# A change to a kernel

A Trainium2 kernel in raw Bass for eight cores. Each change is traced through the code before it is run; then its result is given, and at the end why.

## The inputs

From the reference program:

~~~python
kernel_name = 'mk_conv_attn_hybrid_d2_conv_nchw96_83e6d9'
~~~

The reference program's inputs, by name, type and shape, before any split over the cores:

~~~text
x: float32 [8, 96, 56, 56]
L0_conv_w_qkv: float32 [288, 96]
L0_conv_b_qkv: float32 [288]
L0_conv_w_dm: float32 [49, 64, 7, 7]
L0_conv_b_dm: float32 [49]
L0_conv_bias_table: float32 [49, 3]
L0_conv_w_proj: float32 [96, 96]
L0_conv_b_proj: float32 [96]
L1_attn_Wqkv: float32 [96, 288]
L1_attn_bqkv: float32 [288]
L1_attn_Wff: float32 [96, 96]
L1_attn_bff: float32 [96]
L1_ffn_W1: float32 [384, 96]
L1_ffn_b1: float32 [384]
L1_ffn_W2: float32 [96, 384]
L1_ffn_b2: float32 [96]
~~~

## The kernel

This version passes the check below. Parts that the changes do not touch are left out, as marked.

~~~python
import concourse.bass as bass
from concourse import mybir
from contextlib import ExitStack
F32, F32R, BF16 = mybir.dt.float32, mybir.dt.float32r, mybir.dt.bfloat16
F16, F8 = mybir.dt.float16, mybir.dt.float8e5
ALU = mybir.AluOpType
ACT = mybir.ActivationFunctionType
AX = mybir.AxisListType
CORES = 8
C, H, W = 96, 56, 56
N = H * W
NH, HD, WIN = 3, 32, 7
NO = WIN * WIN
PAD = WIN // 2
HP, WP = H + 2 * PAD, W + 2 * PAD
CA = C + 1
ROWS2 = H // 2
ROWP = HP // 2
NP = 7
TILES = 15
PN = ROWP * TILES
XN = HP * TILES
MN = ROWS2 * (W // 4)
YT = 4
ZERO, HALF, TWO, MTWO, ONE, MONE, INF = range(NP)
# ... lines 26 to 34 stand in the diff
KDVE = (MTWO, MONE, INF)
KACT = (ZERO, HALF, TWO, ONE)
LAST_EV = 8
LAST_LG = 3
T = 4
# ... lines 40 to 42 left out
T = 4
QW = T + WIN - 1
NQ = QW * QW
NB1 = W // T
NB = NB1 * NB1
HB = NB // 2
UNITS = NH * 4
SEG, LEAD = 131, 30
NCH = 7
CP = N // NCH
CB = NB // NCH
SR = CP // W + 2 * PAD
VR = 6
QUADS = NB // 4
ZG = 4
ZSUB = [(0, 2), (2, 4), (4, 6), (6, 7)]
STRIPS = 5
PT = CP // 4
# ... lines 61 to 64 left out
AV = (("value_sum", 0, 0), ("windows", 0, 2), ("windows", 0, 3), ("project", 1), ("tok_split", 2),
      ("value_sum", 0, 1), ("tok_n", 2), ("residual", 1), ("windows", -1, 0), ("value_sum", 0, 2), ("tok_t", 1),
      ("value_sum", 0, 3), ("windows", -1, 1), ("gram", 2))
ONCE = {0: [("soft_max", UNITS - 2)], 1: [("soft_exp", UNITS - 2)], 2: [("probs", UNITS - 2)],
        3: [("soft_max", UNITS - 1)], 4: [("soft_exp", UNITS - 1), ("strip", 5)], 6: [("probs", UNITS - 1)],
        8: [("strip", 6)]}
SLOT = (("ln2_n", 1), ("attn", 0), ("hidden", 2, 0), ("ln2", 0), ("q_bf16", 1), ("hidden", 2, 1),
        ("hidden", 2, 2), ("ffn_out", 3), ("xq", 1), ("ffn_bias", 3))
# ... lines 73 to 87 stand in the diff
            out.append(("conv", h, k, 0))
# ... lines 89 to 108 stand in the diff
                out.append(("prep", prep))
                prep += 1
            if h == NH - 1 and k == 6:
                out.append(("windows", 0))
# ... lines 113 to 126 stand in the diff
                    out.append((what, t, *m))
    out.append(("gram_sum",))
    out += [("chain", c) for c in range(CHAIN)]
    for k in range(NCH + 3):
        for what, behind, *m in SLOT:
            if what == "attn":
# ... lines 133 to 137 left out
def build(nc, x_d, w_qkv, b_qkv, w_dm, b_dm, table, w_proj, b_proj, wqkv1, bqkv1, wff, bff,
          w1, b1, w2, b2, out_d):
    ctx = ExitStack()
    with ctx:
        def sb(name, shape, dt=F32):
            return ctx.enter_context(nc.sbuf_tensor(name, shape, dt))
# ... lines 144 to 155 stand in the diff
        hid_ps, y_ps = (PS[5], PS[4], PS[1]), PS[2]
        ident = sb("ident", [128, 128])
        identb = sb("identb", [128, 128], BF16)
        x1 = sb("x1", [C, N])
        xp = sb("xp", [CA, HP * WP])
        ws = sb("ws", [128, 1576])
        lg = sb("lg", [2 * NO, T, MN])
        ev = sb("ev", [2 * NO, 7, MN])
        ex = sb("ex", [HB, 2, 8, NO])
        exw = sb("exw", [HB, 4, T * (SEG + 1)])
        ah = sb("ah", [128, NB, NH * T * T], F16)
# ... lines 167 to 173 stand in the diff
        wpt = sb("wpt", [C, C])
        ph = sb("ph", [CA, NH, C])
        bo = sb("bo", [2 * NO, NH]); bdm = sb("bdm", [2 * NO, 1])
        bp = sb("bp", [C, 1])
        gmat = sb("gmat", [C, C])
# ... lines 179 to 187 left out
        with ExitStack() as conv_ctx:
            dx = conv_ctx.enter_context(nc.sbuf_tensor("dx", [128, 6, PN], F32))
            gx = conv_ctx.enter_context(nc.sbuf_tensor("gx", [128, 4, PN], F32))
            rx = conv_ctx.enter_context(nc.sbuf_tensor("rx", [128, 2, PN], F32))
            pl = conv_ctx.enter_context(nc.sbuf_tensor("pl", [128, NP, PN], F32))
# ... lines 193 to 222 left out
        s_b1q = ws[:, 1232:1233].bitcast(F8)[:, 0:FF]
        s_b2q = ws[0:C, 1233:1234].bitcast(F8)[:, 0:1]
        s_w1b = ws[:, 1240:1384].bitcast(BF16).rearrange("p (m c) -> p m c", m=FF)
        s_w2b = ws[0:C, 1384:1576].bitcast(BF16)
# ... lines 227 to 252 stand in the diff
         attn_mm, t1_ok, t1_t, q8_ok, qb_ok, xq_t, xq_ok,
         hid_mm, h16_ok, h16b_ok, h16c_ok, h8_ok, y_mm, y16_ok, y16b_ok, o_ok, out_ok0, out_ok1) = \
            [S[n] for n in names.split()]
        out_ok, x_in = (out_ok0, out_ok1), (x_in0, x_in1)
        N_CONST_GN, N_CONST_QK, N_CONST, N_WIN, N_ALL = 3, 9, 15, 17, 20
        xp_v = xp[:, :].rearrange("p (r c) -> p r c", c=WP)
        x1_rows = x1[:, :].rearrange("p (r c) -> p r c", c=W)
        XN_ROWS = ((0, 32), (32, H))
# ... lines 261 to 277 stand in the diff
            flat = exw[:, slot * 2 + vy, 0:T * (SEG + 1)]
            return flat.rearrange("p (x s) -> p x s", s=SEG + 1)[:, :, LEAD:LEAD + WIN * QW]\
                .rearrange("p x (i j) -> p x i j", j=QW)[:, :, :, 0:WIN]
        def unit(g):
            return g // 2 % 2, g // 4, g % 2
        def lt_bank(g):
            return PS[6] if g % 2 and g < UNITS - 2 else PS[3]
# ... lines 285 to 287 left out
        def probs_v(t, g, vy):
            half, h, a = unit(g)
            n0 = h * T * T + (2 * a + vy) * T
# ... lines 291 to 299 left out
        def run(stages):
            for what, *a in ORDER:
                if what in stages:
                    stages[what](*a)
        block = ctx.enter_context(nc.Block())
        @block.sync
        def _(e):
# ... lines 307 to 315 left out
            for dst, src in (
# ... lines 317 to 326 left out
                e.dma_start(dst, src, allow_slow_non_contiguous=True).then_inc(w_in, 16)
# ... lines 328 to 334 left out
        def _(e):
            made = [0]
            def const(ins):
                ins.then_inc(const_ok, 1)
                made[0] += 1
                e.wait_ge(const_ok, made[0])
# ... lines 341 to 350 left out
            const(e.affine_select(out=ident[:, :], in_=ident[:, :], compare_op=ALU.not_equal, fill=1.0, base=0,
                                  pattern=[[-1, 128]], channel_multiplier=1))
            const(e.memset(mhalf[:, :], -0.5))
            e.memset(xp[:, 0:PAD * WP + PAD], 0.0)
            e.memset(xp[:, (HP - PAD) * WP - PAD:HP * WP], 0.0)
            const(e.memset(bass.AP(xp, PAD * WP + PAD + W, [[HP * WP, CA], [WP, H - 1], [1, 2 * PAD]]), 0.0))
# ... lines 357 to 372 stand in the diff
                    const(e.memset(vh[:, :, :, CA:128], 0.0))
                    const(e.memset(vl[:, :, :, CA:128], 0.0))
                    assert made[0] == N_WIN
                elif 1 < t < STRIPS:
                    e.wait_ge(conv_ok, NP * NH)
                elif t >= STRIPS:
                    e.wait_ge(win_ok, 7 * (t - STRIPS + 1))
                src = bass.AP(xp, 2 * T * t * WP, [[HP * WP, CA], [T, NB1], [WP, SR], [1, QW]])
                dst = strip_buf[t % STRIPS].rearrange("p (b y x) -> p b y x", y=SR, x=QW)
                e.tensor_copy(dst, src).then_inc(strip_ok, 1)
# ... lines 383 to 387 left out
            def rstd(n):
                e.wait_ge(mv_ok, n + 1)
                e.tensor_scalar(trs[:, n % 2, :], tmv[:, n % 2, :, 1], 1e-5, None, ALU.add).then_inc(eps_ok, 1)
                e.wait_ge(eps_ok, n + 1)
                e.tensor_tensor(trs[:, n % 2, :], trs[:, n % 2, :], mhalf[0:PT, :], ALU.pow).then_inc(trs_ok, 1)
# ... lines 393 to 396 left out
            def ffn_out(t):
# ... lines 398 to 400 left out
                e.tensor_tensor(xo[:, t % 2, :], x1[:, t * CP:(t + 1) * CP], y16, ALU.add).then_inc(o_ok, 1)
            run({"strip": strip_part, "tok_t": rstd, "tok_split": tok_split,
                 "ln2": lambda t: rstd(NCH + t), "ffn_out": ffn_out})
        @block.tensor
# ... lines 405 to 430 stand in the diff
                if h == 0:
# ... lines 432 to 439 stand in the diff
                                    xp_v[:, 2 * r0 + f:2 * r1:2, :], start=True, stop=True)
                last.then_inc(raw_mm, 1)
            def conv(h, k, part):
                gg = product(h, k)
                if part == 0:
# ... lines 445 to 457 stand in the diff
                        last = e.matmul(conv_bank(gg), wt[:, weight(k, part), y * 2 * NO:(y + 1) * 2 * NO], rhs,
                                        start=(part == 0 and y == 0 and term == 0),
                                        stop=(part == GROUPS[k] - 1 and y == YT - 1 and term == 2))
                if part == GROUPS[k] - 1:
                    last.then_inc(conv_ok, 1)
            def prep(n):
                b = prep_ps
                if n == 0:
                    e.wait_ge(w_in, 16 * NW)
                    e.wait_ge(const_ok, N_CONST)
# ... lines 468 to 485 left out
            def soft_max(g):
                e.wait_ge(lg_ok, LAST_LG * (g // 4 + 1))
                e.wait_ge(ev_free, len(KDVE) * (g // 4 + 1))
                if g == UNITS - 1:
                    e.wait_ge(al_ok, 2 * g)
                elif g >= 2:
                    e.wait_ge(al_ok, 2 * g - 2)
                for x in range(T):
                    last = e.transpose(lt_bank(g)[0:HB, x * 2 * NO:(x + 1) * 2 * NO], lg_v(g, x),
                                       ident[0:2 * NO, 0:2 * NO])
# ... lines 496 to 501 stand in the diff
                    o0 = LEAD - QW * (2 * (g % 2) + vy)
                    for px in range(T):
                        o = px * SEG + o0
                        last = e.transpose(probs_bank(g, vy)[0:NQ, px:T * (HB - 1) + px + 1:T],
                                           exw[:, g % 2 * 2 + vy, o:o + NQ], ident[0:HB, 0:HB])
                    last.then_inc(pt_ok, 1)
            def windows(q):
                t = q // 7
                if q % 7 == 0:
                    strip_wait(e, t)
# ... lines 512 to 520 stand in the diff
                    by, bx = (4 * q + b) // NB1 - 2 * t, (4 * q + b) % NB1
                    o = (bx * SR + T * by) * QW
                    last = e.transpose(win_ps[q % 3][0:NQ, b * CA:(b + 1) * CA],
                                       strip_buf[t % STRIPS][:, o:o + NQ], ident[0:CA, 0:CA])
                last.then_inc(win_ok, 1)
            def value_sum(zg):
# ... lines 527 to 529 left out
                e.wait_ge(al_ok, 2 * UNITS if 4 * q1 > HB else 2 * UNITS - 4)
# ... lines 531 to 534 left out
                for q in range(q0, q1):
                    for b in range(4):
                        blk = 4 * q + b
                        o = (blk - 4 * q0) * NH * T * T
                        for n, (a, v) in enumerate(((ah, vh), (al, vh), (ah, vl))):
                            last = e.matmul(z_ps[zg % 2][:, o:o + NH * T * T], v[:, q % VR, b, :],
                                            a[0:NQ, blk, :], start=(n == 0), stop=(n == 2))
# ... lines 542 to 548 stand in the diff
                    last = e.matmul(proj_ps[0:C, 0:CP], ph[:, h, :], zv[:, :, h * T * T:(h + 1) * T * T],
                                    start=(h == 0), stop=(h == NH - 1))
                last.then_inc(proj_ok, 1)
            def to_tokens(bank, t):
                for k in range(4):
                    last = e.transpose(bank[0:PT, k * C:(k + 1) * C],
                                       x1[:, t * CP + k * PT:t * CP + (k + 1) * PT], ident[0:C, 0:C])
                return last
            def tok_transpose(t):
                e.wait_ge(x1_ok, t + 1)
                e.wait_ge(tok_ok, t)
                e.wait_ge(al_ok, 2 * UNITS)
                to_tokens(tok1_ps, t).then_inc(tok_t, 1)
            def gram(t):
# ... lines 563 to 568 left out
                for k in range(4):
                    for n, (a, b) in enumerate(((0, 0), (0, 1), (1, 0))):
                        last = e.matmul(gram_ps[:, 0:CA], thl[:, t % 2, k, a, :], thl[:, t % 2, k, b, 0:CA],
                                        start=(t == 0 and k == 0 and n == 0),
                                        stop=(t == NCH - 1 and k == 3 and n == 2))
                last.then_inc(gram_ok, 1)
# ... lines 575 to 592 left out
            def xq_part(t):
                e.wait_ge(qb_ok, t + 1)
                for k in range(4):
                    last = e.transpose(token_ps[t % 2][0:C, k * PT // 2:(k + 1) * PT // 2].bitcast(BF16),
                                       qb[:, k, :], identb[0:PT, 0:PT])
                last.then_inc(xq_t, 1)
# ... lines 599 to 606 left out
            def ffn_out(t):
                e.wait_ge(h8_ok, FF * (t + 1))
                e.wait_ge(y16_ok, t)
                for m in range(FF):
                    last = e.matmul(y_ps[0:C, 0:CP], w2t[:, m, :], h8[:, t % 2, m, :],
                                    start=(m == 0), stop=(m == FF - 1))
                last.then_inc(y_mm, 1)
            run({"w": weights, "raw": raw, "conv": conv, "prep": prep, "soft_max": soft_max, "probs": probs, "windows": windows,
                 "value_sum": value_sum, "project": project, "tok_t": tok_transpose, "gram": gram, "chain": chain,
                 "attn": attn, "ln2": ln2, "xq": xq_part, "hidden": hidden, "ffn_out": ffn_out})
        @block.scalar
        def _(e):
            def copy(out, in_):
# ... lines 620 to 633 stand in the diff
                    scaled(wch[:, weight(k, grp), :], wt_bank(k, grp), GSCALE[k]).then_inc(wch_ok, 1)
            def raw(h, n):
# ... lines 636 to 642 stand in the diff
                    .then_inc(raw_ok, 1)
            def qk(h, k):
                gg = product(h, k)
                e.wait_ge(xf_ok, XF_OPS * h + XF_READY[k])
                if h:
                    e.wait_ge(conv_ok, gg - NP + 1)
                copy(qkh[:, k, :], pl[:, k, :]).then_inc(qk_hi, 1)
            def evac(h, k):
                if k in KACT:
                    e.wait_ge(conv_ok, product(h, k) + 1)
                    e.wait_ge(ev_ok, LAST_EV * h)
                    if k == ONE:
                        e.wait_ge(ev_free, len(KDVE) * h + 1)
                    slot = {ZERO: 0, HALF: 1, TWO: 2, ONE: 2}[k]
                    copy(ev[:, slot, :], conv_bank(product(h, k))).then_inc(ev_act, 1)
            def quantise():
                e.wait_ge(w_in, 16 * NW)
# ... lines 660 to 671 stand in the diff
                for vy in range(2):
                    e.wait_ge(pt_ok, 2 * g + vy + 1)
                    copy(probs_v(ah, g, vy), probs_ps(g, vy)).then_inc(ah_ok, 1)
            def windows(q):
                e.wait_ge(win_ok, q + 1)
                if q == 0:
                    e.wait_ge(const_ok, N_WIN)
                if q >= VR:
                    e.wait_ge(z_mm, group_of_quad(q - VR) + 1)
                copy(vh[:, q % VR, :, 0:CA], win_v(q)).then_inc(vh_ok, 1)
            def value_sum(zg):
# ... lines 683 to 686 left out
                n0, n1 = (4 * NH * T * T * b for b in ZSUB[sub])
                copy(z_sb[:, t % 2, n0:n1], z_ps[zg % 2][0:CA, 0:n1 - n0]).then_inc(z_ok, 1)
            def tok_split(t):
# ... lines 690 to 692 left out
                else:
                    e.wait_ge(const_ok, N_ALL)
                copy(thl[:, t % 2, :, 0, 0:CA], tok[:, t % 2, :, :]).then_inc(th_ok, 1)
            def gram(t):
                e.wait_ge(gram_ok, t + 1)
                copy(zx[0:CA, t * CP:(t + 1) * CP], tok_t_ps[0:CA, 0:CP]).then_inc(xt_t, 1)
            def q_bf16(t):
                e.wait_ge(q8_ok, t + 1)
                e.wait_ge(xq_t, t)
                copy(qb[:, :, :], q8[:, :, :]).then_inc(qb_ok, 1)
            def xq_part(t):
# ... lines 704 to 706 left out
                copy(xq[t % 2], token_ps[t % 2][0:C, 0:CP // 2].bitcast(BF16)).then_inc(xq_ok, 1)
            def hidden(t, m):
# ... lines 709 to 712 left out
                copy(h, hid_ps[m][:, 0:CP]).then_inc(h16_ok, 1)
                if m < FF - 1:
                    e.wait_ge(h16_ok, f + 1)
                    e.activation(h, h, ACT.Relu, bias=b1q[:, m:m + 1]).then_inc(h16b_ok, 1)
            def ffn_out(t):
# ... lines 718 to 729 stand in the diff
                last = e.bn_stats(gst[:, k, :], x1[:, k * CP:(k + 1) * CP])
            last.then_inc(gst_ok, 1)
# ... lines 732 to 745 stand in the diff
            e.wait_ge(wqk_pe, 1)
            e.tensor_scalar(wqk[0:C, :, 0:HD], PS[6][0:C, 0:C].rearrange("p (h o) -> p h o", h=NH), scale,
                            None, ALU.mult).then_inc(wqk_ok, 1)
            e.wait_ge(wqk_pe, 2)
            e.tensor_copy(wqk[0:C, :, HD:2 * HD], PS[7][0:C, 0:C].rearrange("p (h o) -> p h o", h=NH))\
             .then_inc(wqk_ok, 1)
            e.wait_ge(gn_rs, 1)
            for r0, r1 in XN_ROWS:
                e.tensor_scalar(xp_v[0:C, PAD + r0:PAD + r1, PAD:PAD + W], x1_rows[:, r0:r1, :], gdv[:, 0:1],
                                gdv[:, 3:4], ALU.subtract, ALU.mult).then_inc(xn_ok, 1)
            mixes = [0]
            def mixed(out, a, by, b):
                if mixes[0]:
                    e.wait_ge(comb_ok, mixes[0])
# ... lines 760 to 793 stand in the diff
                    n = weight(k, grp)
                    e.wait_ge(wch_ok, n + 1)
                    e.scalar_tensor_tensor(wcl[:, n, :], wt_bank(k, grp), GSCALE[k], wch[:, n, :].bitcast(F32),
                                           ALU.mult, ALU.subtract).then_inc(wcl_ok, 1)
            steps = [0]
            def stepped(out, a, by, b):
                if steps[0]:
                    e.wait_ge(xf_ok, steps[0])
                steps[0] += 1
                e.scalar_tensor_tensor(out, a, by, b, ALU.mult, ALU.add).then_inc(xf_ok, 1)
            def flat(t, a, b):
                return t[:, a:b, :].rearrange("p s n -> p (s n)")
            def transform(h, step):
# ... lines 807 to 816 stand in the diff
                    stepped(pl[:, MTWO, :], rx[:, 0, :], -2.0, rx[:, 1, :])
                elif step == 2:
                    stepped(flat(dx, 1, 4), flat(dx, 1, 4), -4.0, flat(dx, 3, 6))
                    stepped(flat(rx, 0, 2), flat(dx, 1, 3), -0.5, flat(dx, 2, 4))
                    stepped(pl[:, ONE, :], rx[:, 0, :], 1.0, rx[:, 1, :])
# ... lines 822 to 828 left out
            def bias():
                e.wait_ge(w_in, 16 * NW)
                e.tensor_scalar(bo[:, :], bo[:, :], bdm[:, 0:1], None, ALU.add).then_inc(bias_ok, 1)
            def quantise():
                e.wait_ge(w_in, 16 * NW)
# ... lines 834 to 856 left out
            def qk(h, k):
                e.wait_ge(qk_hi, product(h, k) + 1)
                e.tensor_tensor(qkl[:, k, :], pl[:, k, :], qkh[:, k, :].bitcast(F32), ALU.subtract).then_inc(qk_lo, 1)
            def evac(h, k):
# ... lines 861 to 866 left out
                n0, n1 = LAST_EV * h, len(KDVE) * h
                e.wait_ge(conv_ok, product(h, k) + 1)
                if k == MTWO:
                    e.wait_ge(ev_act, len(KACT) * h + 3)
                    e.tensor_tensor(c, e2, m, ALU.add).then_inc(ev_ok, 1)
                    e.tensor_tensor(d, e2, m, ALU.subtract).then_inc(ev_free, 1)
                    e.wait_ge(ev_ok, n0 + 1)
                    e.tensor_tensor(v0, c, eh, ALU.add).then_inc(ev_ok, 1)
                    e.wait_ge(ev_free, n1 + 1)
                    e.scalar_tensor_tensor(v1, d, 4.0, eh, ALU.mult, ALU.add).then_inc(ev_ok, 1)
                    e.wait_ge(ev_ok, n0 + 2)
                    e.tensor_tensor(v0, v0, e0, ALU.add).then_inc(ev_ok, 1)
                    e.scalar_tensor_tensor(c, c, 16.0, eh, ALU.mult, ALU.add).then_inc(ev_ok, 1)
                    e.wait_ge(ev_ok, n0 + 3)
                    e.scalar_tensor_tensor(d, d, 64.0, eh, ALU.mult, ALU.add).then_inc(ev_ok, 1)
                elif k == MONE:
                    e.wait_ge(ev_act, len(KACT) * h + 4)
                    e.wait_ge(bias_ok, 1)
                    e.wait_ge(ev_ok, n0 + 4)
# ... lines 886 to 891 stand in the diff
                    e.scalar_tensor_tensor(lg[:, 1, :], v1, 0.5, e1, ALU.mult, ALU.add).then_inc(lg_ok, 1)
                    e.scalar_tensor_tensor(lg[:, 2, :], c, 0.25, a, ALU.mult, ALU.add).then_inc(lg_ok, 1)
                    e.scalar_tensor_tensor(d, d, 0.125, e1, ALU.mult, ALU.add).then_inc(ev_ok, 1)
                else:
                    e.wait_ge(ev_ok, n0 + 8)
                    e.tensor_tensor(lg[:, 3, :], d, m, ALU.add).then_inc(ev_free, 1)
            def soft_max(g):
# ... lines 899 to 917 stand in the diff
                    e.tensor_tensor(probs_v(al, g, vy), probs_ps(g, vy), probs_v(ah, g, vy), ALU.subtract)\
                     .then_inc(al_ok, 1)
            def windows(q):
                e.wait_ge(vh_ok, q + 1)
                e.tensor_tensor(vl[:, q % VR, :, 0:CA], win_v(q), vh[:, q % VR, :, 0:CA], ALU.subtract)\
                 .then_inc(vl_ok, 1)
            def residual(t):
                e.wait_ge(proj_ok, t + 1)
                e.wait_ge(xb_ok, 1)
                for br in range(2):
# ... lines 928 to 930 left out
                    last = e.tensor_tensor(rows, pv, rows, ALU.add)
                last.then_inc(x1_ok, 1)
            def token_stats(n, bank):
                for k in range(4):
                    last = e.bn_stats(tst[:, n % 2, k, :], bank[0:PT, k * C:(k + 1) * C])
                last.then_inc(st_ok, 1)
                e.wait_ge(st_ok, n + 1)
                for k in range(4):
                    last = e.bn_aggr(tmv[:, n % 2, k, :], tst[:, n % 2, k, :])
                last.then_inc(mv_ok, 1)
            def normalise(n, bank, out, done, **kw):
                e.wait_ge(trs_ok, n + 1)
                for k in range(4):
                    last = e.tensor_scalar(out[:, k, 0:C], bank[0:PT, k * C:(k + 1) * C], tmv[:, n % 2, k, 0:1],
                                           trs[:, n % 2, k:k + 1], ALU.subtract, ALU.mult, **kw)
                last.then_inc(done, 1)
# ... lines 947 to 1002 left out
def kernel(**inputs):
# ... lines 1004 to 1008 left out
    for name in _INS:
# ... lines 1010 to 1013 left out
        args.append(nc.dram_tensor(f"in_{name}", shape, mybir.dt.from_np(a.dtype), kind="ExternalInput").ap())
    args.append(nc.dram_tensor("out_0", (1, C, H, W), F32, kind="ExternalOutput").ap())
# ... lines 1016 to 1018 left out
~~~

## The check

Each version is built for the chip and then run in the instruction-level simulator with its race detector on. The run must end, and the outputs must be finite and agree with the reference within bounds. A version can fail by a data race, a semaphore race, a deadlock, NaN or inf, wrong values, a read of memory that it has not written, or a refusal by the build. The simulator fills memory that was never written with NaN and refuses most reads of bytes that still belong to an earlier tile.

## Change 1, to the kernel above

~~~diff
--- before.py
+++ after.py
@@ -26,9 +26,10 @@
 GROUPS = (2, 2, 2, 2, 2, 2, 1)
 GSCALE = (-1.0 / 2, 32.0 / 45, 1.0 / 36, -1.0 / 60, -1.0 / 3, 1.0 / 9, 1.0)
 XF_OPS = 12
-XF_READY = (3, 2, 5, 6, 9, 10, 12)
+XF_READY = (6, 5, 8, 9, 12, 13, 15)
 XF_FREE = (2, 4, 6, 7)
-COMB_READY = {HALF: 5, TWO: 10, MTWO: 12, ONE: 17, MONE: 19}
+COMB_READY = {HALF: 4, TWO: 8, MTWO: 10, ONE: 14, MONE: 16}
+EXP_HEADS = 2
 RAW = ((0, 8), (8, 16), (16, 24), (24, 31))
 KH = 2 * HD
 WSLOTS = 8
@@ -73,15 +74,19 @@
 def group_of_quad(q):
     return q // 7 * ZG + (q % 7) // 2
 def order():
-    out = [("single", ZERO), ("w", ZERO)] + [("raw", 0, n) for n in range(4)] + [("comb", HALF), ("xf", 0, 0), ("qk", 0, 0)]
-    out += [("w", HALF), ("qk", 0, 1)]
-    early = {(0, 0): [("comb", TWO), ("xf", 0, 1)], (0, 1): [("comb", MTWO)], (0, 2): [("comb", ONE)],
-             (0, 3): [("comb", MONE)], (0, 5): [("xf", 1, 0)], (0, 6): [("xf", 1, 1)],
-             (1, 5): [("xf", 2, 1)]}
-    late = {(0, 1): [("xf", 0, 2)], (0, 2): [("xf", 0, 3), ("bias",), ("single", INF)], (0, 3): [("raw", 1, 0), ("raw", 1, 1)],
-            (0, 4): [("raw", 1, 2), ("raw", 1, 3)], (0, 6): [("xf", 1, 2)], (1, 0): [("xf", 1, 3)],
-            (1, 2): [("raw", 2, 0), ("raw", 2, 1)], (1, 3): [("raw", 2, 2), ("raw", 2, 3)], (1, 4): [("xf", 2, 0)],
-            (1, 6): [("xf", 2, 2)], (2, 0): [("xf", 2, 3)], (2, 4): [("strip", 0), ("strip", 1)]}
+    out = [("single",), ("comb", HALF), ("w", ZERO)] + [("raw", 0, n) for n in range(4)]
+    out += [("xf", 0, 0), ("qk", 0, 0), ("w", HALF), ("qk", 0, 1), ("comb", TWO)]
+    early = {(0, 0): [("xf", 0, 1)], (0, 1): [("xf", 0, 2)], (0, 2): [("xf", 0, 3)], (0, 5): [("xf", 1, 0)],
+             (1, 0): [("xf", 1, 1)], (1, 5): [("xf", 2, 0)], (2, 0): [("xf", 2, 1)]}
+    late = {(0, 0): [("comb", MTWO)], (0, 1): [("comb", ONE)], (0, 2): [("comb", MONE), ("bias",)],
+            (0, 3): [("raw", 1, 0), ("raw", 1, 1)], (0, 4): [("raw", 1, 2), ("raw", 1, 3)],
+            (1, 1): [("xf", 1, 2)], (1, 4): [("xf", 1, 3)], (2, 1): [("xf", 2, 2)], (2, 4): [("xf", 2, 3)],
+            (2, 5): [("strip", 0), ("strip", 1)]}
+    mid = {(1, 2): [("raw", 2, 0)], (1, 3): [("raw", 2, 2)]}
+    soft = {(1, 0): ("soft_max", 0), (1, 1): ("soft_exp", 0), (2, 0): ("soft_max", 1), (2, 1): ("soft_exp", 1),
+            (3, 0): ("soft_max", 2), (3, 1): ("soft_exp", 2), (4, 0): ("soft_exp", 3)}
+    soft2 = {(2, 0): ("probs", 0), (3, 0): ("probs", 1), (3, 1): ("soft_max", 3), (4, 0): ("probs", 2),
+             (4, 1): ("probs", 3)}
     prep = 0
     for h in range(NH):
         for k in range(NP):
@@ -89,20 +94,26 @@
             out += early.get((h, k), [])
             if h or k:
                 out.append(("evac", h - (k == 0), (k - 1) % NP))
-            if h and k < 4:
-                out.append(("soft_max", 4 * h - 4 + k))
-            if GROUPS[k] == 2:
-                out.append(("conv", h, k, 1))
+            for part in range(2):
+                if part and GROUPS[k] == 2:
+                    out += mid.get((h, k), [])
+                    out.append(("conv", h, k, 1))
+                for table in (soft, soft2):
+                    if h and (k, part) in table:
+                        what, u = table[k, part]
+                        out.append((what, 4 * h - 4 + u))
             ahead = NP * h + k + 2
             if h == 0 and k + 2 < NP:
                 out.append(("w", k + 2))
+            if ("xf", h, 3) in late.get((h, k), []) or ("xf", h, 2) in late.get((h, k), []):
+                out += late[h, k]
             if ahead < NP * NH:
                 out.append(("qk", *divmod(ahead, NP)))
-            out += late.get((h, k), [])
-            if h and k < 4:
-                out.append(("soft_exp", 4 * h - 4 + k))
-            if h and 1 <= k < 5:
-                out.append(("probs", 4 * h - 5 + k))
+            if ("xf", h, 3) not in late.get((h, k), []) and ("xf", h, 2) not in late.get((h, k), []):
+                out += late.get((h, k), [])
+            if (h, k) in mid:
+                what, hh, n = mid[h, k][0]
+                out.append((what, hh, n + 1))
             if h == 1 and k == 0:
                 out.append(("quantise",))
             elif h and prep < 11:
@@ -113,14 +124,14 @@
     out += [("evac", NH - 1, INF)]
     out += [("strip", t) for t in range(2, 5)]
     g = UNITS - 4
-    out += [("soft_max", g), ("soft_max", g + 1), ("windows", 1), ("soft_exp", g), ("probs", g), ("windows", 2), ("windows", 3),
-            ("soft_exp", g + 1), ("probs", g + 1)]
+    out += [("windows", 1), ("windows", 2), ("soft_max", g), ("soft_max", g + 1), ("windows", 3), ("soft_exp", g),
+            ("windows", 4), ("probs", g), ("soft_exp", g + 1), ("windows", 5), ("probs", g + 1)]
     for k in range(NCH + 2):
         for what, behind, *m in AV:
             t = k - behind
             if 0 <= t < NCH:
                 if what == "windows":
-                    out += [("windows", t * 7 + q) for q in range(*ZSUB[m[0]]) if t * 7 + q >= 4]
+                    out += [("windows", t * 7 + q) for q in range(*ZSUB[m[0]]) if t * 7 + q >= 6]
                 elif what == "value_sum":
                     out += [("value_sum", t * ZG + m[0])] + ONCE.get(t * ZG + m[0], [])
                 else:
@@ -144,12 +155,12 @@
         x_img = x_d.rearrange("b c h w -> (b c) (h w)")
         out_img = out_d.rearrange("b c h w -> (b c) (h w)")
         PS = [ctx.enter_context(nc.psum_tensor(f"bank{b}", [128, 512], F32)) for b in range(8)]
-        conv_ps = (PS[0], PS[1])
-        raw_ps = (PS[2], PS[5])
+        conv_ps = (PS[0], PS[1], PS[5])
+        raw_ps, gn_ps = (PS[2], PS[0], PS[1]), PS[5]
         wt_ps = (PS[3], PS[4])
         pt_ps = PS[4]
         prep_ps = PS[7]
-        win_ps, z_ps = (PS[2], PS[1], PS[0]), PS[6:8]
+        win_ps, z_ps = (PS[2], PS[0], PS[1]), PS[6:8]
         proj_ps, tok1_ps, gram_ps = PS[5], PS[3], PS[4]
         tok_t_ps = PS[5]
         token_ps, attn_ps = (PS[3], PS[0]), (PS[6], PS[7])
@@ -167,7 +178,7 @@
         al = sb("al", [128, NB, NH * T * T], F16)
         gst = sb("gst", [C, NCH, 6]); gmv = sb("gmv", [C, 2]); gdv = sb("gdv", [C, 4])
         tst = sb("tst", [PT, 2, 4, 6]); tmv = sb("tmv", [PT, 2, 4, 2]); trs = sb("trs", [PT, 2, 4])
-        mx = sb("mx", [HB, 2, 8]); sm = sb("sm", [HB, 2, 8]); rs = sb("rs", [HB, 8])
+        mx = sb("mx", [HB, 2, 8]); sm = sb("sm", [HB, 2, 8]); rs = sb("rs", [HB, 2, 8])
         mhalf = sb("mhalf", [128, 4])
         wqk = sb("wqk", [CA, NH, 2 * HD])
         wv = sb("wv", [C, CA])
@@ -227,26 +238,27 @@
         dm_n = KH * WIN
         s_ah = ah[:, :, :].rearrange("p b n -> p (b n)").bitcast(F32)
         s_raw = s_ah[0:NO, 0:dm_n * WIN]
-        s_mix = s_ah[:, dm_n * WIN:dm_n * WIN + 3 * KH * WIN].rearrange("p (k y c) -> p k y c", k=3, c=KH)
-        s_w = al[:, :, :].rearrange("p b n -> p (b n)").bitcast(F32)[:, 0:WSLOTS * KH * (WIN + 2)]
-        s_w = s_w.rearrange("p (k n) -> p k n", k=WSLOTS)
+        s_ring = s_ah[0:NO, 0:WSLOTS * KH * (WIN + 2)].rearrange("p (k n) -> p k n", k=WSLOTS)
+        s_tap = al[:, :, :].rearrange("p b n -> p (b n)").bitcast(F32)[0:NO, 0:WIN * KH * (WIN + 2)]
+        s_tap = s_tap.rearrange("p (k n) -> p k n", k=WIN)
+        s_mix = lg[0:NO, :, :].rearrange("p x n -> p (x n)")[:, 0:3 * dm_n].rearrange("p (k n) -> p k n", k=3)
         names = """
-         x_in0 x_in1 w_dm_in w_qk_in w_in const_ok dm_pad_ok wqk_pe wqk_ok wt_pe wch_ok wcl_ok one_ok comb_ok
+         x_in0 x_in1 w_dm_in w_qk_in w_in const_ok dm_pad_ok wqk_pe wqk_ok wt_pe wch_ok wcl_ok tap_ok ring_ok comb_ok
          quant_ok quant_ok2 prep_pe prep_ok bias_ok
          gst_ok gn_st gn_mm gn_mean gn_var gn_var2 geps_ok gn_rs xn_ok xb_ok raw_mm raw_ok xf_ok
          qk_hi qk_lo conv_ok ev_act ev_free ev_ok lg_ok
-         lt_ok mx_ok ex_ok rs_ok exw_ok pt_ok ah_ok al_ok
+         lt_ok mx_ok sub_ok ex_ok sm_ok rs_ok exw_ok exw1_ok pt_ok ah_ok al_ok
          strip_ok win_ok vh_ok vl_ok z_mm z_ok proj_ok x1_ok
          tok_t st_ok mv_ok eps_ok trs_ok tok_ok th_ok tl_ok gram_ok xt_t
          gs_ok chain_mm chain_ok
          attn_mm t1_ok t1_t q8_ok qb_ok xq_t xq_ok
          hid_mm h16_ok h16b_ok h16c_ok h8_ok y_mm y16_ok y16b_ok o_ok out_ok0 out_ok1"""
         S = {n: ctx.enter_context(nc.semaphore(n)) for n in names.split()}
-        (x_in0, x_in1, w_dm_in, w_qk_in, w_in, const_ok, dm_pad_ok, wqk_pe, wqk_ok, wt_pe, wch_ok, wcl_ok, one_ok, comb_ok,
+        (x_in0, x_in1, w_dm_in, w_qk_in, w_in, const_ok, dm_pad_ok, wqk_pe, wqk_ok, wt_pe, wch_ok, wcl_ok, tap_ok, ring_ok, comb_ok,
          quant_ok, quant_ok2, prep_pe, prep_ok, bias_ok,
          gst_ok, gn_st, gn_mm, gn_mean, gn_var, gn_var2, geps_ok, gn_rs, xn_ok, xb_ok, raw_mm, raw_ok, xf_ok,
          qk_hi, qk_lo, conv_ok, ev_act, ev_free, ev_ok, lg_ok,
-         lt_ok, mx_ok, ex_ok, rs_ok, exw_ok, pt_ok, ah_ok, al_ok,
+         lt_ok, mx_ok, sub_ok, ex_ok, sm_ok, rs_ok, exw_ok, exw1_ok, pt_ok, ah_ok, al_ok,
          strip_ok, win_ok, vh_ok, vl_ok, z_mm, z_ok, proj_ok, x1_ok,
          tok_t, st_ok, mv_ok, eps_ok, trs_ok, tok_ok, th_ok, tl_ok, gram_ok, xt_t,
          gs_ok, chain_mm, chain_ok,
@@ -261,17 +273,28 @@
         def product(h, k):
             return NP * h + k
         def raw_bank(n):
-            return raw_ps[n % 2]
+            return raw_ps[n] if n < len(raw_ps) else raw_ps[0]
         def conv_bank(gg):
-            return conv_ps[gg % 2][0:2 * NO, 0:MN]
+            return conv_ps[gg % 3][0:2 * NO, 0:MN]
+        def conv_released(e, gg):
+            h, k = divmod(gg, NP)
+            if k in KACT:
+                e.wait_ge(ev_act, len(KACT) * h + KACT.index(k) + 1)
+            else:
+                e.wait_ge(ev_free, len(KDVE) * h + KDVE.index(k) + 1)
         def weight(k, grp):
             return 2 * k + grp
-        def tap(x):
-            return s_raw.rearrange("p (c y x) -> p y c x", y=WIN, x=WIN)[:, :, :, x]
-        def mix(n):
-            return s_mix[0:NO, n, :, :]
+        def tap(x0, x1):
+            return s_tap[:, x0:x1, KH:KH * (WIN + 1)]
+        def mix(n0, n1):
+            return s_mix[:, n0:n1, :]
+        def turned(k, grp):
+            if k in (ZERO, INF):
+                return s_tap[:, 3 if k == INF else 4 * grp, :]
+            return s_ring[:, (2 * (k - HALF) + grp) % WSLOTS, :]
         def combined(k, grp):
-            return s_w[0:NO, weight(k, grp) % WSLOTS, KH:KH * (WIN + 1)].rearrange("p (y c) -> p y c", c=KH)
+            n = (2 * (k - HALF) + grp) % WSLOTS
+            return s_ring[:, n:n + 1, KH:KH * (WIN + 1)]
         def wt_bank(k, grp):
             return wt_ps[weight(k, grp) % 2][:, 0:YT * 2 * NO]
         def diagonal(slot, vy):
@@ -357,16 +380,18 @@
             const(e.memset(xp_v[C:CA, PAD:PAD + H, PAD:PAD + W], 1.0))
             const(e.memset(bass.AP(pl, INF * PN + TILES - 1, [[NP * PN, 128], [TILES, ROWP]]), 0.0))
             assert made[0] == N_CONST_QK
-            e.wait_ge(gn_var2, 1)
-            e.tensor_scalar(gdv[:, 3:4], gdv[:, 3:4], 1e-5, None, ALU.add).then_inc(geps_ok, 1)
-            e.wait_ge(geps_ok, 1)
-            e.tensor_tensor(gdv[:, 3:4], gdv[:, 3:4], mhalf[0:C, 0:1], ALU.pow).then_inc(gn_rs, 1)
             const(e.memset(exw[:, :, :], 0.0))
             const(e.tensor_copy(identb[:, :], ident[:, :]))
             const(e.memset(mask[:, :], float(LD) ** -0.5))
             blocks(mask, LD)
             const(e.memset(bfr[0:C, :], 0.0))
             assert made[0] == N_CONST
+            e.wait_ge(gn_var2, 1)
+            e.tensor_scalar(gdv[:, 3:4], gdv[:, 3:4], 1e-5, None, ALU.add).then_inc(geps_ok, 1)
+            e.wait_ge(geps_ok, 1)
+            e.tensor_tensor(gdv[:, 3:4], gdv[:, 3:4], mhalf[0:C, 0:1], ALU.pow).then_inc(gn_rs, 1)
+            e.wait_ge(tap_ok, 3)
+            e.memset(s_ring.rearrange("p k (y c) -> p k y c", c=KH)[:, :, 0:WIN + 2:WIN + 1, :], 0.0).then_inc(ring_ok, 1)
             def strip_part(t):
                 if t == 0:
                     e.wait_ge(qk_lo, NP * NH)
@@ -405,26 +430,27 @@
         def _(e):
             e.wait_ge(const_ok, N_CONST_GN)
             e.wait_ge(gn_st, 1)
-            e.matmul(raw_ps[1][0:C, 0:1], gmat[:, :], gmv[:, 0:1], start=True, stop=True).then_inc(gn_mm, 1)
+            e.matmul(gn_ps[0:C, 0:1], gmat[:, :], gmv[:, 0:1], start=True, stop=True).then_inc(gn_mm, 1)
             e.wait_ge(gn_var, 1)
-            e.matmul(raw_ps[1][0:C, 0:1], gmat[:, :], gdv[:, 2:3], start=True, stop=True).then_inc(gn_mm, 1)
+            e.matmul(gn_ps[0:C, 0:1], gmat[:, :], gdv[:, 2:3], start=True, stop=True).then_inc(gn_mm, 1)
             e.wait_ge(const_ok, N_CONST_QK)
             e.wait_ge(w_qk_in, 16 * 3)
             for m in range(2):
                 e.transpose(PS[6 + m][0:C, 0:C], s_qkv[:, m, :], ident[0:C, 0:C]).then_inc(wqk_pe, 1)
             def weights(k):
                 if k in (ZERO, INF):
-                    e.wait_ge(one_ok, 1 if k == ZERO else 2)
+                    e.wait_ge(tap_ok, 1 if k == ZERO else 2)
                     e.wait_ge(dm_pad_ok, 1)
                 else:
                     e.wait_ge(comb_ok, COMB_READY[k])
+                    e.wait_ge(ring_ok, 1)
                 for grp in range(GROUPS[k]):
                     n = weight(k, grp)
                     if n >= 2:
                         e.wait_ge(wcl_ok, n - 1)
                     for yy in range(2 * YT):
                         last = e.transpose(wt_bank(k, grp)[:, yy * NO:(yy + 1) * NO],
-                                           s_w[0:NO, n % WSLOTS, yy * KH:yy * KH + 2 * KH], ident[0:NO, 0:NO])
+                                           turned(k, grp)[:, yy * KH:yy * KH + 2 * KH], ident[0:NO, 0:NO])
                     last.then_inc(wt_pe, 1)
             def raw(h, n):
                 g = 4 * h + n
@@ -432,8 +458,8 @@
                     e.wait_ge(wqk_ok, 3)
                     e.wait_ge(gn_var2, 1)
                     e.wait_ge(xn_ok, 1 if n < 2 else 2)
-                if g >= 2:
-                    e.wait_ge(raw_ok, g - 1)
+                if g >= 3:
+                    e.wait_ge(raw_ok, g if h else 1)
                 r0, r1 = RAW[n]
                 for f in range(2):
                     last = e.matmul(raw_bank(g)[64 * f:64 * f + 64, 0:(r1 - r0) * WP], wqk[:, h, :],
@@ -445,13 +471,8 @@
                     if h == 0:
                         e.wait_ge(wcl_ok, weight(k, GROUPS[k] - 1) + 1)
                     e.wait_ge(qk_lo, gg + 1)
-                    if k >= 2:
-                        if k - 2 in KACT:
-                            e.wait_ge(ev_act, len(KACT) * h + KACT.index(k - 2) + 1)
-                        else:
-                            e.wait_ge(ev_free, len(KDVE) * h + KDVE.index(k - 2) + 1)
-                    elif h:
-                        e.wait_ge(ev_free, len(KDVE) * (h - 1) + KDVE.index(k + NP - 2) + 1)
+                    if gg >= 3:
+                        conv_released(e, gg - 3)
                 for y in range(YT):
                     for term, (wt, src) in enumerate(((wch, qkh), (wch, qkl), (wcl, qkh))):
                         rhs = bass.AP(src, k * PN + y * TILES + part, [[NP * PN, 128], [TILES, 2], [2 * TILES, NB1], [1, NB1]])
@@ -496,6 +517,7 @@
                 last.then_inc(lt_ok, 1)
             def probs(g):
                 e.wait_ge(exw_ok, g + 1)
+                e.wait_ge(exw1_ok, g + 1)
                 if g:
                     e.wait_ge(al_ok, 2 * g - 1)
                 for vy in range(2):
@@ -512,9 +534,9 @@
                 if q == 0:
                     e.wait_ge(raw_ok, 4 * NH)
                 elif q == 1:
-                    e.wait_ge(ev_free, len(KDVE) * NH - 1)
+                    conv_released(e, NP * NH - 3)
                 elif q == 2:
-                    e.wait_ge(ev_free, len(KDVE) * NH)
+                    conv_released(e, NP * NH - 2)
                 else:
                     e.wait_ge(vl_ok, q - 2)
                 for b in range(4):
@@ -542,7 +564,7 @@
                 last.then_inc(z_mm, 1)
             def project(t):
                 e.wait_ge(z_ok, ZG * (t + 1))
-                e.wait_ge(raw_ok, 4 * NH)
+                conv_released(e, NP * NH - 1)
                 e.wait_ge(xt_t, max(t - 1, 0))
                 zv = z_sb[:, t % 2, :].rearrange("p (b n) -> p b n", b=CB)
                 for h in range(NH):
@@ -620,14 +642,13 @@
                 return e.activation(out, in_, ACT.Copy)
             def scaled(out, in_, by):
                 return e.activation(out, in_, ACT.Copy, scale=by)
-            def single(k):
-                if k == ZERO:
-                    e.wait_ge(w_dm_in, 16)
-                    copy(combined(ZERO, 0), tap(0))
-                    copy(combined(ZERO, 1), tap(4)).then_inc(one_ok, 1)
-                else:
-                    e.wait_ge(wt_pe, weight(INF, 0) - WSLOTS + 1)
-                    copy(combined(INF, 0), tap(3)).then_inc(one_ok, 1)
+            def single():
+                src = s_raw.rearrange("p (c y x) -> p x y c", y=WIN, x=WIN)
+                dst = s_tap.rearrange("p x (y c) -> p x y c", c=KH)[:, :, 1:WIN + 1, :]
+                e.wait_ge(w_dm_in, 16)
+                copy(dst[:, 0:5:4], src[:, 0:5:4]).then_inc(tap_ok, 1)
+                copy(dst[:, 1:4], src[:, 1:4]).then_inc(tap_ok, 1)
+                copy(dst[:, 5:7], src[:, 5:7]).then_inc(tap_ok, 1)
             def weights_high(k):
                 for grp in range(GROUPS[k]):
                     e.wait_ge(wt_pe, weight(k, grp) + 1)
@@ -636,7 +657,7 @@
                 g = 4 * h + n
                 e.wait_ge(raw_mm, g + 1)
                 if h and n == 0:
-                    e.wait_ge(xf_ok, XF_OPS * h)
+                    e.wait_ge(xf_ok, XF_OPS * (h - 1) + XF_READY[ONE] - 1)
                 r0, r1 = RAW[n]
                 src = bass.AP(raw_bank(g), 0, [[512, 128], [1, 6], [WP, r1 - r0], [T, TILES]])
                 copy(dx[:, :, r0 * TILES:r1 * TILES].rearrange("p s (r n) -> p s r n", n=TILES), src)\
@@ -660,12 +681,27 @@
                 e.wait_ge(xn_ok, len(XN_ROWS))
                 e.activation(x1[:, :], x1[:, :], ACT.Identity, bias=bp[:, 0:1]).then_inc(xb_ok, 1)
             def soft_max(g):
-                e.wait_ge(mx_ok, g + 1)
-                e.wait_ge(exw_ok, max(g - 1, 0))
-                for n in range(8):
-                    last = e.activation(ex[:, g % 2, n, :], lt_bank(g)[0:HB, n * NO:(n + 1) * NO], ACT.Exp,
-                                        bias=mx[:, g % 2, n:n + 1], accum_out=sm[:, g % 2, n:n + 1])
+                if g < 4 * EXP_HEADS:
+                    e.wait_ge(mx_ok, g + 1)
+                    e.wait_ge(exw_ok, max(g - 1, 0))
+                    e.wait_ge(exw1_ok, max(g - 1, 0))
+                    for n in range(8):
+                        last = e.activation(ex[:, g % 2, n, :], lt_bank(g)[0:HB, n * NO:(n + 1) * NO], ACT.Exp,
+                                            bias=mx[:, g % 2, n:n + 1])
+                else:
+                    e.wait_ge(sub_ok, g - 4 * EXP_HEADS + 1)
+                    last = e.activation(ex[:, g % 2, :, :], ex[:, g % 2, :, :], ACT.Exp)
                 last.then_inc(ex_ok, 1)
+            def soft_exp(g):
+                e.wait_ge(rs_ok, g + 1)
+                if g == 0:
+                    e.wait_ge(const_ok, N_CONST)
+                e.wait_ge(pt_ok, max(2 * g - 2, 0))
+                dst = diagonal(g % 2, 1)
+                for px in range(T):
+                    last = e.activation(dst[:, px], ex[:, g % 2, 2 * px, :].rearrange("p (i j) -> p i j", j=WIN),
+                                        ACT.Copy, scale=rs[:, g % 2, 2 * px:2 * px + 1])
+                last.then_inc(exw1_ok, 1)
             def probs(g):
                 if g == 0:
                     e.wait_ge(wcl_ok, 2 * NP - 1)
@@ -718,12 +754,12 @@
                 e.wait_ge(y_mm, t + 1)
                 e.wait_ge(o_ok, t)
                 copy(y16, y_ps[0:C, 0:CP]).then_inc(y16_ok, 1)
-            run({"single": single, "w": weights_high, "raw": raw, "qk": qk, "evac": evac, "quantise": quantise, "soft_max": soft_max, "probs": probs,
+            run({"single": single, "w": weights_high, "raw": raw, "qk": qk, "evac": evac, "quantise": quantise, "soft_max": soft_max, "soft_exp": soft_exp, "probs": probs,
                  "windows": windows, "value_sum": value_sum, "tok_split": tok_split, "gram": gram, "q_bf16": q_bf16,
                  "xq": xq_part, "hidden": hidden, "ffn_out": ffn_out})
         @block.vector
         def _(e):
-            e.memset(s_w[0:NO, :, :].rearrange("p k (y c) -> p k y c", c=KH)[:, :, 0:WIN + 2:WIN + 1, :], 0.0).then_inc(dm_pad_ok, 1)
+            e.memset(s_tap.rearrange("p k (y c) -> p k y c", c=KH)[:, :, 0:WIN + 2:WIN + 1, :], 0.0).then_inc(dm_pad_ok, 1)
             for k in range(NCH):
                 if k in (0, NCH // 2):
                     e.wait_ge(x_in[k // 3], 16)
@@ -732,14 +768,14 @@
             e.wait_ge(gst_ok, 1)
             e.bn_aggr(gmv[:, :], gst[:, :, :]).then_inc(gn_st, 1)
             e.wait_ge(gn_mm, 1)
-            e.tensor_copy(gdv[:, 0:1], raw_ps[1][0:C, 0:1]).then_inc(gn_mean, 1)
+            e.tensor_copy(gdv[:, 0:1], gn_ps[0:C, 0:1]).then_inc(gn_mean, 1)
             e.wait_ge(gn_mean, 1)
             e.tensor_tensor(gdv[:, 1:2], gmv[:, 0:1], gdv[:, 0:1], ALU.subtract).then_inc(gn_mean, 1)
             e.wait_ge(gn_mean, 2)
             e.scalar_tensor_tensor(gdv[:, 2:3], gdv[:, 1:2], gdv[:, 1:2], gmv[:, 1:2], ALU.mult, ALU.add)\
              .then_inc(gn_var, 1)
             e.wait_ge(gn_mm, 2)
-            e.tensor_copy(gdv[:, 3:4], raw_ps[1][0:C, 0:1]).then_inc(gn_var2, 1)
+            e.tensor_copy(gdv[:, 3:4], gn_ps[0:C, 0:1]).then_inc(gn_var2, 1)
             scale = float(HD) ** -0.5
             e.wait_ge(w_qk_in, 16 * 3)
             e.tensor_scalar(wqk[C:CA, :, 0:HD], wqk[C:CA, :, 0:HD], scale, None, ALU.mult).then_inc(wqk_ok, 1)
@@ -760,34 +796,18 @@
                 mixes[0] += 1
                 e.scalar_tensor_tensor(out, a, by, b, ALU.mult, ALU.add).then_inc(comb_ok, 1)
             def combine(k):
-                if weight(k, 1) >= WSLOTS:
-                    e.wait_ge(wt_pe, weight(k, 1) - WSLOTS + 1)
+                first, by = {HALF: (0.25, 0.5), TWO: (4.0, 2.0), MTWO: (4.0, -2.0), ONE: (1.0, 1.0),
+                             MONE: (1.0, -1.0)}[k]
+                if k in (HALF, TWO, ONE):
+                    e.wait_ge(tap_ok, 3)
+                    mixed(mix(0, 2), tap(2, 4), first, tap(0, 2))
+                    mixed(mix(2, 3), tap(6, 7), first, tap(4, 5))
                 if k == HALF:
-                    e.wait_ge(w_dm_in, 16)
-                    a, b = combined(k, 0), combined(k, 1)
-                    mixed(a, tap(3), 0.5, tap(2))
-                    mixed(b, tap(6), 0.5, tap(5))
-                    mixed(a, a, 0.5, tap(1))
-                    mixed(b, b, 0.5, tap(4))
-                    mixed(a, a, 0.5, tap(0))
-                elif k == TWO:
-                    mixed(mix(0), tap(2), 4.0, tap(0))
-                    mixed(mix(1), tap(3), 4.0, tap(1))
-                    mixed(mix(2), tap(6), 4.0, tap(4))
-                    mixed(combined(k, 0), mix(1), 2.0, mix(0))
-                    mixed(combined(k, 1), tap(5), 2.0, mix(2))
-                elif k == MTWO:
-                    mixed(combined(k, 0), mix(1), -2.0, mix(0))
-                    mixed(combined(k, 1), tap(5), -2.0, mix(2))
-                elif k == ONE:
-                    mixed(mix(0), tap(2), 1.0, tap(0))
-                    mixed(mix(1), tap(3), 1.0, tap(1))
-                    mixed(mix(2), tap(6), 1.0, tap(4))
-                    mixed(combined(k, 0), mix(1), 1.0, mix(0))
-                    mixed(combined(k, 1), tap(5), 1.0, mix(2))
-                else:
-                    mixed(combined(k, 0), mix(1), -1.0, mix(0))
-                    mixed(combined(k, 1), tap(5), -1.0, mix(2))
+                    e.wait_ge(ring_ok, 1)
+                elif 2 * (k - HALF) >= WSLOTS:
+                    e.wait_ge(wt_pe, weight(k - WSLOTS // 2, 1) + 1)
+                mixed(combined(k, 0), mix(1, 2), by, mix(0, 1))
+                mixed(combined(k, 1), tap(5, 6), by, mix(2, 3))
                 assert mixes[0] == COMB_READY[k]
             def weights_low(k):
                 for grp in range(GROUPS[k]):
@@ -807,10 +827,12 @@
                 if h:
                     e.wait_ge(qk_lo, NP * (h - 1) + XF_FREE[step])
                 if step == 0:
-                    e.wait_ge(raw_ok, 4 * h + 4)
-                    stepped(flat(gx, 0, 4), flat(dx, 0, 4), -1.0, flat(dx, 2, 6))
-                    stepped(flat(pl, ZERO, HALF + 1), flat(gx, 0, 2), -4.0, flat(gx, 2, 4))
-                    stepped(pl[:, ZERO, :], pl[:, ZERO, :], -0.5, pl[:, HALF, :])
+                    for r0, r1, n in (((0, 16, 2), (16, ROWP, 4)) if h == 0 else ((0, ROWP, 4),)):
+                        e.wait_ge(raw_ok, 4 * h + n)
+                        c = slice(r0 * TILES, r1 * TILES)
+                        stepped(gx[:, 0:4, c], dx[:, 0:4, c], -1.0, dx[:, 2:6, c])
+                        stepped(pl[:, ZERO:HALF + 1, c], gx[:, 0:2, c], -4.0, gx[:, 2:4, c])
+                        stepped(pl[:, ZERO, c], pl[:, ZERO, c], -0.5, pl[:, HALF, c])
                 elif step == 1:
                     stepped(flat(rx, 0, 2), flat(gx, 1, 3), -0.5, flat(gx, 2, 4))
                     stepped(pl[:, TWO, :], rx[:, 0, :], 2.0, rx[:, 1, :])
@@ -886,6 +908,7 @@
                     e.scalar_tensor_tensor(a, m, bh, e1, ALU.add, ALU.add).then_inc(ev_ok, 1)
                     e.scalar_tensor_tensor(e1, e1, bh, m, ALU.add, ALU.subtract).then_inc(ev_free, 1)
                     e.wait_ge(lt_ok, 4 * h)
+                    e.wait_ge(comb_ok, COMB_READY[MONE])
                     e.wait_ge(ev_ok, n0 + 7)
                     e.tensor_tensor(lg[:, 0, :], v0, a, ALU.add).then_inc(lg_ok, 1)
                     e.wait_ge(ev_free, n1 + 2)
@@ -899,19 +922,25 @@
                 e.wait_ge(lt_ok, g + 1)
                 lt = lt_bank(g)[0:HB, 0:8 * NO].rearrange("p (x o) -> p x o", o=NO)
                 e.tensor_reduce(mx[:, g % 2, :], lt, axis=AX.X, op=ALU.max, negate=True).then_inc(mx_ok, 1)
+                if g >= 4 * EXP_HEADS:
+                    e.wait_ge(mx_ok, g + 1)
+                    e.wait_ge(exw_ok, g - 1)
+                    e.wait_ge(exw1_ok, g - 1)
+                    e.tensor_tensor(ex[:, g % 2, :, :], lt, mx[:, g % 2, :].unsqueeze(2).to_broadcast([HB, 8, NO]),
+                                    ALU.add).then_inc(sub_ok, 1)
             def soft_exp(g):
                 e.wait_ge(ex_ok, g + 1)
-                e.reciprocal(rs[:, :], sm[:, g % 2, :]).then_inc(rs_ok, 1)
+                e.tensor_reduce(sm[:, g % 2, :], ex[:, g % 2, :, :], axis=AX.X, op=ALU.add).then_inc(sm_ok, 1)
+                e.wait_ge(sm_ok, g + 1)
+                e.wait_ge(exw1_ok, max(g - 1, 0))
+                e.reciprocal(rs[:, g % 2, :], sm[:, g % 2, :]).then_inc(rs_ok, 1)
                 e.wait_ge(rs_ok, g + 1)
                 if g == 0:
                     e.wait_ge(const_ok, N_CONST)
                 e.wait_ge(pt_ok, max(2 * g - 2, 0))
-                for vy in range(2):
-                    last = e.tensor_tensor(
-                        diagonal(g % 2, vy),
-                        ex[:, g % 2, 1 - vy:8:2, :].rearrange("p x (i j) -> p x i j", j=WIN),
-                        rs[:, 1 - vy:8:2].unsqueeze(2).unsqueeze(3).to_broadcast([HB, T, WIN, WIN]), ALU.mult)
-                last.then_inc(exw_ok, 1)
+                e.tensor_tensor(diagonal(g % 2, 0), ex[:, g % 2, 1:8:2, :].rearrange("p x (i j) -> p x i j", j=WIN),
+                                rs[:, g % 2, 1:8:2].unsqueeze(2).unsqueeze(3).to_broadcast([HB, T, WIN, WIN]),
+                                ALU.mult).then_inc(exw_ok, 1)
             def probs(g):
                 for vy in range(2):
                     e.wait_ge(ah_ok, 2 * g + vy + 1)
~~~

### Trace

1. The diff, in order.
- Constants: XF_READY shifted by 3 (XF_OPS stays 12), new COMB_READY, EXP_HEADS = 2.
- `order()`: single, comb, xf, raw, soft_max, soft_exp, probs and windows all move.
- Banks: conv gets PS0/1/5, raw PS2/0/1, group-norm PS5, win PS2/0/1.
- `rs` is doubled. Scratch: ring in `ah`, taps in `al`, mixes in `lg`.
- New semaphores tap_ok, ring_ok, sub_ok, sm_ok, exw1_ok.
- GpSimd: the rstd moves behind the constants; ring pads are cleared.
- PE: new waits in weights, raw, conv, probs, windows, project.
- ACT: `single`, soft_max without accumulator, a half of soft_exp.
- DVE: combine, split step 0, sums by reduction.

2. XF counts. Head 0 runs step 0 over (0,16) and (16,31): 6 ops instead of 3, so HALF is complete at 5 and ZERO at 6. Step 1 gives 7, 8, 9 (TWO 8, MTWO 9). Step 2 prints dx 10, rx 11, ONE 12. Head 0 totals 15. Head 1 step 0 ends at 18, and `XF_OPS * h + XF_READY[k]` gives 12+6 = 18. Head 1's INF is 27 = 15+12. The unchanged 12 agrees.

3. Is MONE made before its qk? `qk(1,5)` is emitted at (1,3) (ahead = 12), while `("xf",1,3)` comes at (1,4). If step 3 made MONE, DVE would sit on qk_hi ahead of its own producer. The rest of `transform` is left out, but XF_FREE = (2, 4, 6, 7) says step 2 waits until planes 0..5 are consumed, so it writes ONE and MONE; step 3 frees plane 6 only. MONE is op 13, the fourth of step 2, and `("xf",1,2)` is at late (1,1). qk(1,6) is emitted at (1,4), after xf(1,3) because the new branch puts late first there. No cycle.

4. Remaining transform order. Head 0: xf(0,1) early (0,0) before qk(0,2); xf(0,2) early (0,1) before qk(0,4); xf(0,3) early (0,2) before qk(0,6). xf(1,0) at early (0,5) needs raw_ok 8: raws at late (0,3), (0,4). xf(2,0) at early (1,5) needs raw_ok 12: mid at (1,2) and (1,3) emits raw 0..3 in order. xf(2,2) at late (2,1) precedes qk(2,4) at (2,2); xf(2,3) at (2,4) precedes qk(2,6). XF_FREE waits: xf(2,2) needs qk_lo 13, and qk(1,5) was earlier. All point backwards.

5. Can raw overwrite dx too soon? Head 1 waits xf_ok 0+12-1 = 11, the rx op that reads dx; head 2 waits 23 = 15+8, the same op. ONE reads rx. Step 3's reads are left out; the printed lines show no later dx read. In head 0 the first piece waits raw_ok 2 and reads columns 0..239, while ACT writes from 240 on. Disjoint.

6. Raw and conv banks. Raws 0, 1, 2 take PS2, PS0, PS1; raw 3 takes PS2 after raw_ok 1; later ones use PS2 after raw_ok g. conv 0 on PS0 waits qk_lo 1, which follows raw_ok 4. conv 2 on PS5 comes after DVE's group-norm copies, which precede xn and hence raw. conv gg waits for gg-3: gg 3 waits ev_act 1 (evac(0,0) emitted at (0,1)); gg 20 waits for 17, MTWO, ev_free 7. DVE's MTWO reads the bank twice, the ev_free op being second.

7. Hand-over to windows: window 1 on PS0 waits for 18 (ONE, ev_act 12); window 2 on PS1 waits for 19 (MONE, ev_free 8); project on PS5 waits for 20 (INF, ev_free 9). Window 0 on PS2 waits raw_ok 12. Each bank's last reader is covered.

8. Scratch. The ring is 8·576 = 4608 of 4704 words in `ah`, on top of `s_raw`. GpSimd clears pads after tap_ok 3, when all raw reads are over; DVE's first ring write waits ring_ok 1. Taps: 7·576 = 4032 words in `al`. Mixes: 3·448 = 1344 of `lg`'s 1568. `lg` is first rewritten in evac MONE behind comb_ok 16. `ah` is first rewritten at probs(0) behind wcl_ok 13, so every transpose from ring and taps is done; `al` follows ah_ok.

9. Combine. HALF: mix0 = t0+t2/4, mix1 = t1+t3/4, mix2 = t4+t6/4, then 0.5 as the second factor: four ops, the right polynomial. TWO 8, MTWO 10, ONE 14, MONE 16 match. MONE reuses ring slots 0, 1 after wt_pe ≥ 4, the two HALF transposes. Each `w` comes after its comb: w MTWO at (0,1) after comb at late (0,0); w MONE at (0,3) after late (0,2). Tap writes by ACT skip the pad columns that DVE clears, and PE waits for both.

10. GpSimd hang? It waits gn_var2, gives gn_rs, then waits tap_ok 3. ACT's `single` is first in its order and needs only the DMA. DVE needs gn_rs before ring_ok. No cycle.

11. Softmax, g = 0, 5. ACT's exp waits exw_ok and exw1_ok g-1 before rewriting ex[g%2]. DVE sums ex, waits sm_ok, and waits exw1_ok g-1 before overwriting rs[g%2]: for g = 5 that is 4, so unit 3's ACT read is over. ACT writes `diagonal(g % 2, 1)` from even rows, DVE vy 0 from odd ones, as the removed loop paired them. Both wait pt_ok 2g-2. PE now waits for both exw_ok and exw1_ok. The Trainium skill gives ACT a per-partition pointer scale, so `scale=rs` is legal.

12. g ≥ 8: DVE adds the negated maximum, with mx_ok awaited, into ex after exw/exw1 g-1; sub_ok g-7 releases ACT's in-place exp. For g = 8, both counts need 7, all emitted in head 2. soft_max(2) on PE needs al_ok 2; probs(0) at (2,0) precedes it at (3,0). soft_max(3) needs al_ok 4; probs(1) is at (3,0), this one at (3,1). The `probs_bank` definition is left out; g = 11's al_ok 22 still separates units 10 and 11 on PS3.

13. Does DVE's same-engine chain have its waits? The Trainium skill warns that a DVE read after write needs a semaphore. reduce→reciprocal has sm_ok, reciprocal→multiply has rs_ok, mixes wait comb_ok each, step-0 pieces wait inside `stepped`.

14. Windows: 1 to 5 go ahead of the loop and the filter becomes ≥ 6, so numbering stays gapless; VR = 6 slots hold 0..5, and 6 waits z_mm 1 after value_sum(0). strip 0 at (2,5) waits qk_lo 21, from qk(2,6) at (2,4).

15. Every traced access is ordered. The riskiest is the raw write into dx at the earlier xf_ok 11, closed by `XF_OPS * (h - 1) + XF_READY[ONE] - 1` landing on the last printed dx read. The left-out step 3 and `probs_bank` remain as doubt. The forecast is a pass.

Verdict before the run: it passes the check (chance of passing: 83 in 100).

### Result

The version passed the check. It also gave the right result on a Trainium2 chip.

## Why change 1 passed

A near version deadlocked:

~~~text
DeadlockException: Deadlock detected!
simulate(): machine quiescent with 30 timeline(s) still parked — deadlock:
  core 0 I-133: parked on SemWait { wait: SyncWait { sync_type: semaphore, id: 134, ant_name: Some("qk_lo"), wait_mode: sem_ge_imm, wait_value: Some(21), wait_reg: None }, receive_overhead_ns: 35 }
  core 0 I-2658: parked on SemWait { wait: SyncWait { sync_type: semaphore, id: 132, ant_name: Some("xf_ok"), wait_mode: sem_ge_imm, wait_value: Some(27), wait_reg: None }, receive_overhead_ns: 8 }
[cut]
~~~

From that version to this one:

~~~diff
--- before.py
+++ after.py
@@ -658,5 +658,5 @@
                 e.wait_ge(raw_mm, g + 1)
                 if h and n == 0:
-                    e.wait_ge(xf_ok, XF_OPS * h + 3)
+                    e.wait_ge(xf_ok, XF_OPS * (h - 1) + XF_READY[ONE] - 1)
                 r0, r1 = RAW[n]
                 src = bass.AP(raw_bank(g), 0, [[512, 128], [1, 6], [WP, r1 - r0], [T, TILES]])
~~~

The tightest place is ACT's refill of `dx` for head 2. `order()` puts `("raw", 2, 0)` in the middle of (1, 2), while `("xf", 1, 3)` comes only in `late` at (1, 4). ACT therefore may wait only for transforms that DVE issues before (1, 2).

The line `e.wait_ge(xf_ok, XF_OPS * (h - 1) + XF_READY[ONE] - 1)` asks for 12+12-1 = 23 at h = 2. Head 0 gives 15, head 1's steps 0 and 1 reach 21, and step 2, already issued at `late` (1, 1), gives 22 to 25. Op 23 is the printed rx op that reads `dx`.

The near version asks for `XF_OPS * h + 3` = 27, exactly the message's `xf_ok` value, and thus for head 1's step 3. Between the two, DVE must do qk(1, 4), which waits for `qk_hi` 12; ACT posts it only after raw(2, 0). That closes the cycle. The message prints the `xf_ok` 27 wait; DVE's side is cut, so `qk_hi` is the likely partner. The parked `qk_lo` 21 fits strip 0's `NP * NH` and is a consequence. At h = 1 the near wait is 15, already issued at `early` (0, 2).

The rule, from the code: an in-order queue must not wait on work which the other queue reaches only after this queue's later output.

The trace in hindsight. Step 5 names the right line and value 23, and step 15 calls it the riskiest, but both treat it only as protection of `dx` from early overwriting. The hang was not tested there: step 3's "`("xf",1,2)` is at late (1,1)" was never set against raw(2, 0) in the middle of (1, 2).

Step 12 is false in "all emitted in head 2": count 7 covers units 0 to 6, of which 0 to 3 are emitted in head 1 and 4 to 6 in head 2. The order still holds.

Steps 3 and 5 rested on left-out `transform` lines, step 12 on the left-out `probs_bank`. The simulator pass shows no race there in that run; the chip result was also right.

To carry over. When a change moves a refill earlier in a shared issue order, recount the semaphore value it waits for and check that the other engine issues that increment before it needs anything this queue does after the wait, besides checking that the last reader is covered.
